# Waits on the Pool engine around the low-part subtractions of the attention values and their 26-row remainders

A Trainium2 kernel in raw Bass, reviewed for correctness before it was run.

## The reference

~~~python
import numpy as np
import jax
import jax.numpy as jnp
def _softmax(x, axis=-1):
    return jax.nn.softmax(x, axis=axis)
def _gelu(x):
    return jax.nn.gelu(x, approximate=True)
def _silu(x):
    return jax.nn.silu(x)
def _sigmoid(x):
    return jax.nn.sigmoid(x)
def _layernorm(x, axis=-1, eps=1e-05):
    m = jnp.mean(x, axis=axis, keepdims=True)
    v = jnp.var(x, axis=axis, keepdims=True)
    return (x - m) / jnp.sqrt(v + eps)
def _scatter_add(tgt, idx, src, axis=0):
    return tgt.at[idx].add(src)
def _segment_sum(src, seg, n):
    return jax.ops.segment_sum(src, seg, n)
kernel_name = 'mk_flamingo_gated_d1_seqx_r4_81bc9b'
def setup_inputs(seed: int=0):
    np.random.seed(seed)
    _w = jnp.asarray
    def _rec_inputs():
        import jax
        import jax.numpy as jnp
        _rk = jax.random.key(seed)
        x = 7.22e-05 + 1 * jax.random.normal(jax.random.fold_in(_rk, 1), (4, 1024, 256), jnp.float32)
        _lenS = 1024 - jax.random.randint(jax.random.fold_in(_rk, 7), (4,), 0, max(1, 1024 // 4) + 1, jnp.int32)
        _lenS2 = 154 - jax.random.randint(jax.random.fold_in(_rk, 8), (4,), 0, max(1, 154 // 4) + 1, jnp.int32)
        _ctx_1024P = jax.random.normal(jax.random.fold_in(_rk, 11), (4, 16, 256), jnp.float32)
        _ctx_1024c = jax.random.dirichlet(jax.random.fold_in(_rk, 511), 0.3 * jnp.ones((16,), jnp.float32), (4, 154))
        _ctx_1024t = jnp.einsum('bsk,bkd->bsd', _ctx_1024c, _ctx_1024P)
        _ctx_1024t = _ctx_1024t * jax.lax.rsqrt(jnp.mean(jnp.square(_ctx_1024t)) + 1e-12) * 0.953939
        ctx_1024 = 2.81802e-05 + 1.00001 * (_ctx_1024t + 0.3 * jax.random.normal(jax.random.fold_in(_rk, 611), (4, 154, 256), jnp.float32))
        _g = jax.random.normal(jax.random.fold_in(_rk, 9001), (2, 1), jnp.float32)
        _g = jnp.sign(_g) * jnp.maximum(jnp.abs(_g), 1.0) + (_g == 0) * 1.0
        g_xattn = _g[0]
        g_ffn = _g[1]
        return (x, ctx_1024, g_xattn, g_ffn)
    x, ctx_1024, g_xattn, g_ffn = _rec_inputs()
    def _L0_xattn_setup():
        import jax, jax.numpy as jnp
        import numpy as np
        B, T, S, D = (4, 512, 1024, 256)
        TOP_K = 32
        def _read(query, mem_state, top_k, Wq, bq, Wk, bk, Wv, bv, Wo, bo):
            b, t, d = query.shape
            s = mem_state.shape[1]
            scale = 1.0 / np.sqrt(d)
            q = query @ Wq.T + bq
            k = mem_state @ Wk.T + bk
            v = mem_state @ Wv.T + bv
            scores = jnp.einsum('btd,bsd->bts', q, k) * scale
            if top_k < s:
                vals, idx = jax.lax.top_k(scores, top_k)
                b_ix = jnp.arange(b)[:, None, None]
                t_ix = jnp.arange(t)[None, :, None]
                masked = jnp.full_like(scores, -jnp.inf)
                scores = masked.at[b_ix, t_ix, idx].set(vals)
            attn = jax.nn.softmax(scores, axis=-1)
            ctx = jnp.einsum('bts,bsd->btd', attn, v)
            return ctx @ Wo.T + bo
        key = jax.random.key(seed)
        ks = jax.random.split(key, 12)
        std = 0.02
        inp = {'query': jax.random.normal(ks[0], (B, T, D), dtype=jnp.float32), 'mem_state': jax.random.normal(ks[1], (B, S, D), dtype=jnp.float32), 'top_k': TOP_K, 'Wq': jax.random.normal(ks[2], (D, D), dtype=jnp.float32) * std, 'bq': jnp.zeros((D,), dtype=jnp.float32), 'Wk': jax.random.normal(ks[3], (D, D), dtype=jnp.float32) * std, 'bk': jnp.zeros((D,), dtype=jnp.float32), 'Wv': jax.random.normal(ks[4], (D, D), dtype=jnp.float32) * std, 'bv': jnp.zeros((D,), dtype=jnp.float32), 'Wo': jax.random.normal(ks[5], (D, D), dtype=jnp.float32) * std, 'bo': jnp.zeros((D,), dtype=jnp.float32)}
        return inp
    _L0_xattn_all = _L0_xattn_setup()
    _L0_xattn_in = {k: v for k, v in _L0_xattn_all.items() if k in ('Wq', 'bq', 'Wk', 'bk', 'Wv', 'bv', 'Wo', 'bo')}
    del _L0_xattn_all
    def _L0_ffn_setup():
        import jax, jax.numpy as jnp
        import numpy as np
        HIDDEN = 256
        INTER = 1024
        key = jax.random.key(seed)
        k1, k2, k3, k4, k5 = jax.random.split(key, 5)
        hidden_states = jax.random.normal(k1, (4, 512, HIDDEN), dtype=jnp.float32)
        W1 = jax.random.normal(k2, (HIDDEN, INTER), dtype=jnp.float32) * (1.0 / np.sqrt(HIDDEN))
        b1 = jax.random.normal(k3, (INTER,), dtype=jnp.float32) * 0.02
        W2 = jax.random.normal(k4, (INTER, HIDDEN), dtype=jnp.float32) * (1.0 / np.sqrt(INTER))
        b2 = jax.random.normal(k5, (HIDDEN,), dtype=jnp.float32) * 0.02
        return {'hidden_states': hidden_states, 'W1': W1, 'b1': b1, 'W2': W2, 'b2': b2}
    _L0_ffn_all = _L0_ffn_setup()
    _L0_ffn_in = {k: v for k, v in _L0_ffn_all.items() if k in ('W1', 'b1', 'W2', 'b2')}
    del _L0_ffn_all
    return {'x': x, 'ctx_1024': ctx_1024, 'g_xattn': g_xattn, 'g_ffn': g_ffn, 'L0_xattn_Wq': _L0_xattn_in['Wq'], 'L0_xattn_bq': _L0_xattn_in['bq'], 'L0_xattn_Wk': _L0_xattn_in['Wk'], 'L0_xattn_bk': _L0_xattn_in['bk'], 'L0_xattn_Wv': _L0_xattn_in['Wv'], 'L0_xattn_bv': _L0_xattn_in['bv'], 'L0_xattn_Wo': _L0_xattn_in['Wo'], 'L0_xattn_bo': _L0_xattn_in['bo'], 'L0_ffn_W1': _L0_ffn_in['W1'], 'L0_ffn_b1': _L0_ffn_in['b1'], 'L0_ffn_W2': _L0_ffn_in['W2'], 'L0_ffn_b2': _L0_ffn_in['b2']}
def reference(x, ctx_1024, g_xattn, g_ffn, L0_xattn_Wq, L0_xattn_bq, L0_xattn_Wk, L0_xattn_bk, L0_xattn_Wv, L0_xattn_bv, L0_xattn_Wo, L0_xattn_bo, L0_ffn_W1, L0_ffn_b1, L0_ffn_W2, L0_ffn_b2):
    import jax
    import jax.numpy as jnp
    def _L0_xattn_ref(query, mem_state, top_k, Wq, bq, Wk, bk, Wv, bv, Wo, bo):
        import jax, jax.numpy as jnp
        import numpy as np
        B, T, S, D = (4, 512, 1024, 256)
        TOP_K = 32
        def _read(query, mem_state, top_k, Wq, bq, Wk, bk, Wv, bv, Wo, bo):
            b, t, d = query.shape
            s = mem_state.shape[1]
            scale = 1.0 / np.sqrt(d)
            q = query @ Wq.T + bq
            k = mem_state @ Wk.T + bk
            v = mem_state @ Wv.T + bv
            scores = jnp.einsum('btd,bsd->bts', q, k) * scale
            if top_k < s:
                vals, idx = jax.lax.top_k(scores, top_k)
                b_ix = jnp.arange(b)[:, None, None]
                t_ix = jnp.arange(t)[None, :, None]
                masked = jnp.full_like(scores, -jnp.inf)
                scores = masked.at[b_ix, t_ix, idx].set(vals)
            attn = jax.nn.softmax(scores, axis=-1)
            ctx = jnp.einsum('bts,bsd->btd', attn, v)
            return ctx @ Wo.T + bo
        return _read(query, mem_state, top_k, Wq, bq, Wk, bk, Wv, bv, Wo, bo)
    def _L0_ffn_ref(hidden_states, W1, b1, W2, b2):
        import jax, jax.numpy as jnp
        import numpy as np
        HIDDEN = 256
        INTER = 1024
        h = jax.nn.relu(jnp.einsum('bsh,hi->bsi', hidden_states, W1) + b1)
        return jnp.einsum('bsi,ih->bsh', h, W2) + b2
    x = x + jnp.tanh(g_xattn[0]) * _L0_xattn_ref(_layernorm(x, axis=-1), ctx_1024, 32, L0_xattn_Wq, L0_xattn_bq, L0_xattn_Wk, L0_xattn_bk, L0_xattn_Wv, L0_xattn_bv, L0_xattn_Wo, L0_xattn_bo)
    x = x + jnp.tanh(g_ffn[0]) * _L0_ffn_ref(_layernorm(x, axis=-1), L0_ffn_W1, L0_ffn_b1, L0_ffn_W2, L0_ffn_b2)
    return x
_drawn_inputs = setup_inputs
def setup_inputs(seed=0):
    import zlib
    import numpy as np
    out = dict(_drawn_inputs(seed))
    spreads = {'L0_xattn_bq': (0.0, 0.727),
     'L0_xattn_bk': (0.0, 0.8),
     'L0_xattn_bv': (0.0, 0.306),
     'L0_xattn_bo': (0.0, 0.1)}
    factors = {'L0_ffn_b1': 5.14, 'L0_ffn_b2': 3.7}
    for name, (base, spread) in spreads.items():
        noise = np.random.default_rng([zlib.crc32(name.encode()), seed]).standard_normal(out[name].shape)
        drawn = base * np.exp(spread * noise) if base else spread * noise
        out[name] = jnp.asarray(drawn.astype(out[name].dtype))
    for name, factor in factors.items():
        out[name] = (out[name] * factor).astype(out[name].dtype)
    return out
~~~

## The kernel before

This version failed with a data race:

~~~text
RaceCondition: Serialization hazard (Pool instruction with Q7 core 4 reading SBUF partitions 64-79 then Pool instruction with Q7 core 0 reading SBUF partitions 64-79): the earlier instruction is Pool instruction #25 and engine Pool is only synchronized with Pool instructions through #20 when the current instruction issues; two Q7 cores both reading, or both writing, the same 16 SBUF partitions at the same time can corrupt data and hang the Pool engine (seen on trn2 hardware). Make the Pool engine wait for the earlier instruction's completion before it issues the current one.
Earlier instruction:
I-3936 :  PL TensorTensor wait:S[vals_copied]>=2 out=[dt.float32r@vals_lo_set:[[1024, 128], [1, 256]]] in=[dt.float32@values_set:[[1536, 128], [1, 256]], dt.float32r@vals_hi_set:[[1024, 128], [1, 256]]] op=AluOpType.subtract  update:S[vals_lo_made]++1
Current instruction:
I-3937 :  PL TensorTensor out=[dt.float32r@vals_rest_set+65536:[[1024, 32], [1, 256]]] in=[dt.float32@values_set+98560:[[1536, 32], [1, 256]], dt.float32r@vals_rest_set+65536:[[1024, 32], [1, 256]]] op=AluOpType.subtract  update:S[vals_lo_made]++1
~~~

Parts that the change does not touch are left out, as marked.

~~~python
import concourse.bass as bass
from concourse import mybir
from contextlib import ExitStack
B, T, S, D, F = 4, 1024, 154, 256, 1024
P = 128
TILES = 4
GROUP = TILES * P
GROUPS = B * T // GROUP
PER_BATCH = T // GROUP
KD = D // P
KF = F // P
RING = 4
X_RING = 3
LAG = 2
SR = S - P
TOPK = 32
ROUNDS = TOPK // 8
STEPS = 4 * ROUNDS
SCALE = float(D) ** -0.5
EPS = 1e-5
WARM_UPS = 7
TAKEN = -3.4e38
PIECES = [(0, S), (S, B * S)]
def gated_block(nc, x, x_t, w_k, w_q, ctx_t, w_vo, small, w1, w2, out):
    f32, f32r = mybir.dt.float32, mybir.dt.float32r
    ALU, ACT = mybir.AluOpType, mybir.ActivationFunctionType
    stack = ExitStack()
    with stack:
        def sb(name, shape, dt=f32):
            return stack.enter_context(nc.sbuf_tensor(name, shape, dt))
        def bank(name):
            return stack.enter_context(nc.psum_tensor(name, [P, 512], f32))
        def sem(name):
            return stack.enter_context(nc.semaphore(name))
        with ExitStack() as early:
            def sb_early(name, shape, dt=f32):
                return early.enter_context(nc.sbuf_tensor(name, shape, dt))
# ... lines 38 to 49 left out
        w1_in = sb("w1_in", [P, KD, F])
        w2_in = sb("w2_in", [P, KF, D])
        keys_f32 = sb("keys_f32", [P, KD, (B - 1) * S])
        x_ring = sb("x_ring", [P, X_RING, TILES * D])
        small_in = sb("small_in", [P, 2 + KF + 2 * D])
        wk_t, bk = wk_in[:, :, 0:D], wk_in[:, :, D:D + 1]
        wq, bq = wq_in[:, :, 0:D], wq_in[:, :, D:D + 1]
        wv, wo_t, bv = wvo_in[:, :, 0:D], wvo_in[:, :, D:2 * D], wvo_in[:, :, 2 * D:2 * D + 1]
        b1 = small_in[:, 2:2 + KF]
        bo = small_in[:, 2 + KF:2 + KF + D]
        b2 = small_in[:, 2 + KF + D:2 + KF + 2 * D]
        ident = sb("ident", [P, P])
        ones = sb("ones", [P, P])
# ... lines 63 to 78 left out
        w1_lo = sb("w1_lo", [P, KD, F], f32r)
        w2_hi = sb("w2_hi", [P, KF, D], f32r)
        w2_lo = sb("w2_lo", [P, KF, D], f32r)
        b2_pair = sb("b2_pair", [P, 2, D])
        stats1 = sb("stats1", [P, TILES, 6])
# ... lines 84 to 127 left out
        vals_ps_made, vals_copied = sem("vals_ps_made"), sem("vals_copied")
        rest_moved, vals_hi_made, vals_lo_made = sem("rest_moved"), sem("vals_hi_made"), sem("vals_lo_made")
        w1_hi_made, w1_lo_made, w2_hi_made, w2_lo_made = sem("w1_hi_made"), sem("w1_lo_made"), sem("w2_hi_made"), sem("w2_lo_made")
        b2_made = sem("b2_made")
# ... lines 132 to 139 left out
        x2nt_ps_made, x2nt_hi_made, x2nt_lo_made = sem("x2nt_ps_made"), sem("x2nt_hi_made"), sem("x2nt_lo_made")
        z_made, hid_made, hid_hi_made, hid_lo_made = sem("z_made"), sem("hid_made"), sem("hid_hi_made"), sem("hid_lo_made")
        x2b_made, ffn_made, y_made, y_stored = sem("x2b_made"), sem("ffn_made"), sem("y_made"), sem("y_stored")
        block = stack.enter_context(nc.Block())
# ... lines 144 to 192 left out
        def _(pe):
# ... lines 194 to 288 left out
            def attend(a, p):
# ... lines 290 to 292 left out
                else:
                    pe.wait_ge(vals_lo_made, 2 if a < PER_BATCH else 4)
                    if a > 0:
                        pe.wait_ge(x2nt_lo_made, 2 * a)
# ... lines 297 to 316 left out
            def ffn_in(g, c):
                if c == 0:
                    pe.wait_ge(x2nt_lo_made, 2 * g + 2)
                if g == 0 and c == 0:
                    pe.wait_ge(w1_lo_made, KD)
                    pe.wait_ge(vals_copied, B + 2)
                if KF * g + c >= 2:
                    pe.wait_ge(hid_made, KF * g + c - 1)
                hi, lo = x2nt_hi[g % 2], x2nt_lo[g % 2]
                dst = z_ps[c % 2]
# ... lines 327 to 332 left out
            def ffn_out(g, c):
                slot = c % RING
                if c == 0:
                    if g == 0:
                        pe.wait_ge(sbias_made, 2)
                        pe.wait_ge(w2_lo_made, KF)
                    else:
                        pe.wait_ge(y_made, 2 * g)
                pe.wait_ge(hid_hi_made, KF * g + c + 1)
                for j in range(TILES):
                    dst = y_ps[j // 2][:, (j % 2) * D:(j % 2 + 1) * D]
                    rows = slice(j * P, (j + 1) * P)
                    mm(dst, hid_hi[:, slot, rows], w2_hi[:, c, :], start=c == 0 and j % 2 == 0, stop=False, skip_group_check=True)
                    mm(dst, hid_hi[:, slot, rows], w2_lo[:, c, :], start=False, stop=False, skip_group_check=True)
                pe.wait_ge(hid_lo_made, KF * g + c + 1)
                for j in range(TILES):
                    dst = y_ps[j // 2][:, (j % 2) * D:(j % 2 + 1) * D]
                    rows = slice(j * P, (j + 1) * P)
                    last = mm(dst, hid_lo[:, slot, rows], w2_hi[:, c, :], start=False, stop=c == KF - 1, skip_group_check=True)
                    if c == KF - 1 and j % 2 == 1:
                        last.then_inc(ffn_made, 1)
            warm_up()
# ... lines 355 to 421 left out
        def _(act):
# ... lines 423 to 477 left out
            def w2_to_hi(h):
                act.wait_ge(w2_loaded, 16)
                part = slice(h * KF // 2, (h + 1) * KF // 2)
                func(w2_hi[:, part, :], w2_in[:, part, :], ACT.Copy).then_inc(w2_hi_made, 1)
            def first_xt_to_hi(p):
# ... lines 483 to 514 left out
            def relu(g, c):
                act.wait_ge(z_made, KF * g + c + 1)
                if KF * g + c >= RING:
                    act.wait_ge(hid_lo_made, KF * g + c - RING + 1)
                func(hid_hi[:, c % RING, :], z_ps[c % 2][:], ACT.Relu, bias=b1[:, c:c + 1]).then_inc(hid_hi_made, 1)
                func(hid[:, c % RING, :], z_ps[c % 2][:], ACT.Relu, bias=b1[:, c:c + 1]).then_inc(hid_made, 1)
# ... lines 521 to 594 left out
                    dve.wait_ge(wq_step, k + 1)
                    nc.vector.bn_aggr(wq_mean[:, k, :], wq_stats[:, k, :]).then_inc(wq_step, 1)
                for k in range(KD):
                    dve.wait_ge(wq_step, KD + k + 1)
                    nc.vector.tensor_scalar(wq[:, k, :], wq[:, k, :], wq_mean[:, k, 0:1], None, ALU.subtract).then_inc(wq_step, 1)
            def first_keys_to_lo():
                for m in range(KD):
                    dve.wait_ge(keys_hi_made, m + 1)
                    nc.vector.tensor_tensor(keys[:, m, S:2 * S], key_ps[0][m][:, 0:S], keys[:, m, 0:S], ALU.subtract).then_inc(keys_lo_made, 1)
            def stats_x(n):
                dve.wait_ge(x_loaded, 16 * (n + 1))
                if n >= 2:
                    dve.wait_ge(norm1_step, 2 * (n - 1))
                for j in range(TILES):
                    nc.vector.bn_stats(stats1[:, j, :], x_ring[:, n % X_RING, j * D:(j + 1) * D]).then_inc(stats1_step, 1)
                for j in range(TILES):
                    dve.wait_ge(stats1_step, 2 * TILES * n + j + 1)
                    nc.vector.bn_aggr(mv1[n % 2][:, j, :], stats1[:, j, :]).then_inc(stats1_step, 1)
            def first_xt_to_lo(p):
                dve.wait_ge(first_xt_hi_made, p + 1)
                rows = slice(2 * p * P, 2 * (p + 1) * P)
                nc.vector.tensor_tensor(xt_lo[:, :, rows], xt_in[:, :, rows], xt_hi[:, :, rows],
                                        ALU.subtract).then_inc(first_xt_lo_made, 1)
            def scale_scores(a, p):
                at = (a // PER_BATCH) * S
                dve.wait_ge(scores_made, 2 * a + p + 1)
                if p == 0:
                    dve.wait_ge(norm1_step, 2 * (a + 1))
                rstd = norm1[a % 2][:, 1, :]
                for t in range(2):
                    j = 2 * p + t
                    if a > 0:
                        dve.wait_ge(probs_made, TILES * (a - 1) + j + 1)
                    nc.vector.scalar_tensor_tensor(score[:, j, :], sc_ps[t][:, S:2 * S], rstd[:, j:j + 1],
                                                   score_bias[:, at:at + S], ALU.mult, ALU.add).then_inc(scaled_part, 1)
                for t in range(2):
                    j = 2 * p + t
                    dve.wait_ge(scaled_part, TILES * a + j + 1)
                    nc.vector.scalar_tensor_tensor(score[:, j, :], sc_ps[t][:, 0:S], rstd[:, j:j + 1],
                                                   score[:, j, :], ALU.mult, ALU.add).then_inc(scaled_made, 1)
            def topk_round(a, p, r):
                done = (2 * a + p) * STEPS + 4 * r
                for t in range(2):
                    j = 2 * p + t
                    if r == 0:
                        dve.wait_ge(scaled_made, TILES * a + j + 1)
                    else:
                        dve.wait_ge(topk_step, done - 1 + t)
                    nc.vector.max(top[:, j, 8 * r:8 * r + 8], score[:, j, :] if r == 0 else left[:, j, :]).then_inc(topk_step, 1)
                for t in range(2):
                    j = 2 * p + t
                    dve.wait_ge(topk_step, done + 1 + t)
                    nc.vector.match_replace(left[:, j, :], top[:, j, 8 * r:8 * r + 8], score[:, j, :] if r == 0 else left[:, j, :],
                                            TAKEN).then_inc(topk_step, 1)
            def pick(a, p):
                for t in range(2):
                    j = 2 * p + t
                    dve.wait_ge(topk_step, (2 * a + p) * STEPS + STEPS - 1 + t)
                    dve.wait_ge(probs_made, TILES * a + j + 1)
                    nc.vector.scalar_tensor_tensor(picked[:, j, 0:S], left[:, j, :], TAKEN, probs[:, j, :], ALU.is_equal, ALU.mult,
                                                   accum_out=denom[:, j:j + 1]).then_inc(picked_made, 1)
                dve.wait_ge(picked_made, TILES * a + 2 * p + 2)
                nc.vector.reciprocal(inv_denom[:, 2 * p:2 * p + 2], denom[:, 2 * p:2 * p + 2]).then_inc(inv_made, 1)
            def pt_to_lo(a, p):
                dve.wait_ge(pt_hi_made, 2 * a + p + 1)
                nc.vector.tensor_tensor(pt_lo[:], pt_ps[:, 0:2 * P], pt_hi[:, 0, :], ALU.subtract).then_inc(pt_lo_made, 1)
                nc.vector.tensor_tensor(pt_hi[32:64, 1, :], pt_ps[32:64, 2 * P:4 * P], pt_hi[32:64, 1, :],
                                        ALU.subtract).then_inc(pt_lo_made, 1)
            def residual(a, p):
                dve.wait_ge(att_made, 2 * a + p + 1)
                dve.wait_ge(inv_made, 2 * a + p + 1)
                if a >= 2:
                    dve.wait_ge(y_stored, 32 * (a - 1))
                if a >= 1:
                    dve.wait_ge(x2n_made, TILES * (a - 1) + 2 * p + 2)
                for t in range(2):
                    j = 2 * p + t
                    nc.vector.scalar_tensor_tensor(x2[a % 2][:, j, :], att_ps[:, t * D:(t + 1) * D], inv_denom[:, j:j + 1],
                                                   x_ring[:, a % X_RING, j * D:(j + 1) * D], ALU.mult, ALU.add).then_inc(x2_made, 1)
                for t in range(2):
                    j = 2 * p + t
                    dve.wait_ge(x2_made, TILES * a + j + 1)
                    nc.vector.bn_stats(stats2[:, j, :], x2[a % 2][:, j, :]).then_inc(stats2_step, 1)
                for t in range(2):
                    j = 2 * p + t
                    dve.wait_ge(stats2_step, 2 * TILES * a + 4 * p + t + 1)
                    nc.vector.bn_aggr(mv2[:, j, :], stats2[:, j, :]).then_inc(stats2_step, 1)
            def x2nt_to_lo(a, p):
                dve.wait_ge(x2nt_hi_made, 2 * a + p + 1)
                cols = slice(2 * p * P, 2 * (p + 1) * P)
                nc.vector.tensor_tensor(x2nt_lo[a % 2][:, :, cols], xn_ps[p][:].rearrange("p (k c) -> p k c", k=KD),
                                        x2nt_hi[a % 2][:, :, cols], ALU.subtract).then_inc(x2nt_lo_made, 1)
            def output(g, p):
                dve.wait_ge(ffn_made, 2 * g + p + 1)
                dve.wait_ge(x2b_made, 2 * g + p + 1)
                rows = x2[g % 2][:, 2 * p:2 * p + 2, :]
                nc.vector.scalar_tensor_tensor(rows, y_ps[p][:].rearrange("p (j d) -> p j d", j=2), tanh_g[:, 1:2], rows,
                                               ALU.mult, ALU.add).then_inc(y_made, 1)
            prepare_keys()
            first_xt_to_lo(0)
            stats_x(0)
            first_keys_to_lo()
            first_xt_to_lo(1)
            dve.wait_ge(sbias_made, 1)
            scale_scores(0, 0)
            for r in range(ROUNDS):
                topk_round(0, 0, r)
            pick(0, 0)
            scale_scores(0, 1)
            topk_round(0, 1, 0)
            topk_round(0, 1, 1)
            pt_to_lo(0, 0)
            topk_round(0, 1, 2)
            topk_round(0, 1, 3)
            residual(0, 0)
            pick(0, 1)
            stats_x(1)
            pt_to_lo(0, 1)
            stats_x(2)
            residual(0, 1)
            scale_scores(1, 0)
            x2nt_to_lo(0, 0)
            topk_round(1, 0, 0)
            topk_round(1, 0, 1)
            x2nt_to_lo(0, 1)
            topk_round(1, 0, 2)
            dve.wait_ge(sbias_made, 2)
            for g in range(GROUPS):
                a, n = g + 1, g + 2
                has_a, has_n = a < GROUPS, n < GROUPS
                if g > 0:
                    output(g - 1, 0)
                    output(g - 1, 1)
                if has_a:
                    topk_round(a, 0, 3)
                    pick(a, 0)
                    scale_scores(a, 1)
                    topk_round(a, 1, 0)
                    topk_round(a, 1, 1)
                    pt_to_lo(a, 0)
                    topk_round(a, 1, 2)
                    topk_round(a, 1, 3)
                    residual(a, 0)
                    pick(a, 1)
                if has_n:
                    scale_scores(n, 0)
                    topk_round(n, 0, 0)
                if has_a:
                    pt_to_lo(a, 1)
                if has_n:
                    topk_round(n, 0, 1)
                if has_a:
                    x2nt_to_lo(a, 0)
                    residual(a, 1)
                if n + 1 < GROUPS:
                    stats_x(n + 1)
                if has_a:
                    x2nt_to_lo(a, 1)
                if has_n:
                    topk_round(n, 0, 2)
            output(GROUPS - 1, 0)
            output(GROUPS - 1, 1)
        @block.gpsimd
        def _(pool):
            def prepare():
                nc.gpsimd.memset(ident[:], 0.0).then_inc(pool_zeroed, 1)
                nc.gpsimd.memset(first_rest[:], 0.0).then_inc(pool_zeroed, 1)
                nc.gpsimd.memset(other_rest[:], 0.0).then_inc(pool_zeroed, 1)
                nc.gpsimd.memset(picked[:], 0.0).then_inc(pool_zeroed, 1)
                pool.wait_ge(pool_zeroed, 4)
                nc.gpsimd.affine_select(out=ident[:], in_=ident[:], compare_op=ALU.not_equal, fill=1.0, base=0,
                                        pattern=[[-1, P]], channel_multiplier=1).then_inc(consts_made, 1)
            def stack_first_rest():
                pool.wait_ge(ctx_loaded[0], 16)
                for r in range(3):
                    for k in range(KD):
                        last = nc.gpsimd.tensor_copy(first_rest[:, k, 32 * r:32 * r + SR], ctx_in[:, k, P:S])
                    last.then_inc(rest_made, 1)
            def place_other_rests():
                pool.wait_ge(ctx_loaded[1], 16)
                for k in range(KD):
                    last = nc.gpsimd.tensor_copy(other_rest[:, k, 0:32 * (B - 1)].rearrange("p (b s) -> p b s", s=32)[:, :, 0:SR],
                                                 ctx_in[:, k, S:B * S].rearrange("p (b s) -> p b s", s=S)[:, :, P:S])
                last.then_inc(rest_made, 1)
            def other_keys_to_lo():
                pool.wait_ge(keys_copied, KD)
                pool.wait_ge(keys_hi_made, 2 * KD)
                nc.gpsimd.tensor_tensor(keys_by_batch[:, :, 1:B, 1, :], keys_f32[:].rearrange("p k (b s) -> p k b s", s=S),
                                        keys_by_batch[:, :, 1:B, 0, :], ALU.subtract).then_inc(other_keys_lo_made, 1)
            def scale_bo():
                pool.wait_ge(tanh_made, 1)
                nc.gpsimd.tensor_scalar(vo_part[:, 1, :], bo, tanh_g[:, 0:1], 1.0, ALU.mult, ALU.mult).then_inc(bo_scaled, 1)
            def add_value_bias():
                pool.wait_ge(bo_scaled, 1)
                pool.wait_ge(bv_scaled, 1)
                nc.gpsimd.tensor_tensor(vo_bias[:], vo_part[:, 0, :], vo_part[:, 1, :], ALU.add).then_inc(vo_bias_made, 1)
            def first_values_to_lo():
                pool.wait_ge(vals_hi_made, 2)
                pool.wait_ge(vals_copied, 2)
                nc.gpsimd.tensor_tensor(vals_lo[:, 0, :], values[:, 0, :], vals_hi[:, 0, :], ALU.subtract).then_inc(vals_lo_made, 1)
                nc.gpsimd.tensor_tensor(vals_rest[64:96, 0, :], values[64:96, 1, :], vals_rest[64:96, 0, :],
                                        ALU.subtract).then_inc(vals_lo_made, 1)
            def other_values_to_lo():
                pool.wait_ge(vals_hi_made, B + 1)
                pool.wait_ge(vals_copied, B + 1)
                nc.gpsimd.tensor_tensor(vals_lo[:, 1:B, :], values[:, 2:B + 1, :], vals_hi[:, 1:B, :],
                                        ALU.subtract).then_inc(vals_lo_made, 1)
            def other_rests_to_lo():
                pool.wait_ge(vals_hi_made, B + 2)
                nc.gpsimd.tensor_tensor(vals_rest[64:96, 1:B, :], stacked[64:96], vals_rest[64:96, 1:B, :],
                                        ALU.subtract).then_inc(vals_lo_made, 1)
            def w1_to_lo(k):
                pool.wait_ge(w1_hi_made, k + 1)
                nc.gpsimd.tensor_tensor(w1_lo[:, k, :], w1_in[:, k, :], w1_hi[:, k, :], ALU.subtract).then_inc(w1_lo_made, 1)
            def w2_to_lo(h):
                pool.wait_ge(w2_hi_made, h + 1)
                for c in range(h * KF // 2, (h + 1) * KF // 2, 2):
                    nc.gpsimd.tensor_tensor(w2_lo[:, c:c + 2, :], w2_in[:, c:c + 2, :], w2_hi[:, c:c + 2, :],
                                            ALU.subtract).then_inc(w2_lo_made, 2)
            def scale_b2():
                pool.wait_ge(tanh_made, 1)
                for t in range(2):
                    nc.gpsimd.tensor_scalar(b2_pair[:, t, :], b2, tanh_g[:, 1:2], 1.0, ALU.mult, ALU.mult).then_inc(b2_made, 1)
            def xt_to_lo(n, k):
                pool.wait_ge(xt_hi_made, n)
                nc.gpsimd.tensor_tensor(xt_lo[:, k, :], xt_in[:, k, :], xt_hi[:, k, :], ALU.subtract).then_inc(xt_lo_made, 1)
            def rstd_x(n):
                if n == 0:
                    pool.wait_ge(neg_half_made, 1)
                pool.wait_ge(stats1_step, 2 * TILES * (n + 1))
                if n >= 2:
                    pool.wait_ge(scaled_made, TILES * (n - 1))
                norm = norm1[n % 2]
                nc.gpsimd.tensor_scalar(norm[:, 0, :], mv1[n % 2][:, :, 1], EPS, 1.0, ALU.add, ALU.mult).then_inc(norm1_step, 1)
                pool.wait_ge(norm1_step, 2 * n + 1)
                nc.gpsimd.tensor_tensor(norm[:, 1, :], norm[:, 0, :], neg_half[:], ALU.pow).then_inc(norm1_step, 1)
            def normalise_x2(a, p):
                cols = slice(2 * p, 2 * p + 2)
                pool.wait_ge(stats2_step, 2 * TILES * a + 4 * p + 4)
                nc.gpsimd.tensor_scalar(norm2[:, 0, cols], mv2[:, cols, 1], EPS, 1.0, ALU.add, ALU.mult).then_inc(norm2_step, 1)
                nc.gpsimd.tensor_scalar(norm2[:, 1, cols], mv2[:, cols, 0], -1.0, 0.0, ALU.mult, ALU.add).then_inc(norm2_step, 1)
                pool.wait_ge(norm2_step, 6 * a + 3 * p + 1)
                nc.gpsimd.tensor_tensor(norm2[:, 2, cols], norm2[:, 0, cols], neg_half[:, 0:2], ALU.pow).then_inc(norm2_step, 1)
                pool.wait_ge(norm2_step, 6 * a + 3 * p + 3)
                if a > 0:
                    pool.wait_ge(x2nt_ps_made, 2 * (a - 1) + p + 1)
                for t in range(2):
                    j = 2 * p + t
                    nc.gpsimd.tensor_scalar(x2n[:, j, :], x2[a % 2][:, j, :], norm2[:, 1, j:j + 1], norm2[:, 2, j:j + 1],
                                            ALU.add, ALU.mult).then_inc(x2n_made, 1)
            def add_b2(a, p):
                if a == 0 and p == 0:
                    pool.wait_ge(b2_made, 2)
                pool.wait_ge(x2n_made, TILES * a + 2 * p + 2)
                rows = x2[a % 2][:, 2 * p:2 * p + 2, :]
                nc.gpsimd.tensor_tensor(rows, rows, b2_pair[:], ALU.add).then_inc(x2b_made, 1)
            def hid_to_lo(g, c):
                pool.wait_ge(hid_hi_made, KF * g + c + 1)
                pool.wait_ge(hid_made, KF * g + c + 1)
                slot = c % RING
                nc.gpsimd.tensor_tensor(hid_lo[:, slot, :], hid[:, slot, :], hid_hi[:, slot, :], ALU.subtract).then_inc(hid_lo_made, 1)
            prepare()
            rstd_x(0)
            stack_first_rest()
            scale_bo()
            add_value_bias()
            place_other_rests()
            scale_b2()
            first_values_to_lo()
            w1_to_lo(0)
            w1_to_lo(1)
            xt_to_lo(1, 0)
            xt_to_lo(1, 1)
            normalise_x2(0, 0)
            rstd_x(1)
            w2_to_lo(0)
            normalise_x2(0, 1)
            w2_to_lo(1)
            rstd_x(2)
            other_keys_to_lo()
            for g in range(GROUPS):
                a, n = g + 1, g + 2
                has_a, has_n = a < GROUPS, n < GROUPS
                hid_to_lo(g, 0)
                hid_to_lo(g, 1)
                if has_n:
                    xt_to_lo(n, 0)
                hid_to_lo(g, 2)
                if has_n:
                    xt_to_lo(n, 1)
                if g == 0:
                    add_b2(0, 0)
                    add_b2(0, 1)
                hid_to_lo(g, 3)
                if has_a:
                    normalise_x2(a, 0)
                hid_to_lo(g, 4)
                if g == 0:
                    other_values_to_lo()
                hid_to_lo(g, 5)
                if has_a:
                    add_b2(a, 0)
                    normalise_x2(a, 1)
                hid_to_lo(g, 6)
                hid_to_lo(g, 7)
                if n + 1 < GROUPS:
                    rstd_x(n + 1)
                if g == 0:
                    other_rests_to_lo()
                if has_a:
                    add_b2(a, 1)
def kernel(x, ctx_1024, g_xattn, g_ffn, L0_xattn_Wq, L0_xattn_bq, L0_xattn_Wk, L0_xattn_bk, L0_xattn_Wv, L0_xattn_bv,
           L0_xattn_Wo, L0_xattn_bo, L0_ffn_W1, L0_ffn_b1, L0_ffn_W2, L0_ffn_b2):
    import numpy as np
    import concourse.bacc as bacc
    from concourse.bass_utils import run_bass_kernel_spmd
    def by_partition(a):
        a = np.asarray(a)
        return a.reshape(-1, P, a.shape[-1]).transpose(1, 0, 2)
    def column(v):
        return by_partition(np.asarray(v)[:, None])
    def everywhere(v):
        v = np.asarray(v)
        return np.broadcast_to(v, (P, v.size))
    ctx_rows = np.asarray(ctx_1024).reshape(B * S, D)
    arrays = {
        "x": np.asarray(x).reshape(GROUPS, P, TILES * D),
        "x_t": np.asarray(x).reshape(GROUPS, P, TILES, KD, P).transpose(0, 4, 3, 2, 1).reshape(GROUPS, P, KD, GROUP),
        "w_k": np.concatenate([by_partition(np.asarray(L0_xattn_Wk).T), column(L0_xattn_bk)], axis=2),
        "w_q": np.concatenate([by_partition(L0_xattn_Wq), column(L0_xattn_bq)], axis=2),
        "ctx_t": by_partition(ctx_rows.T),
        "w_vo": np.concatenate([by_partition(L0_xattn_Wv), by_partition(np.asarray(L0_xattn_Wo).T), column(L0_xattn_bv)], axis=2),
        "small": np.concatenate([everywhere(g_xattn), everywhere(g_ffn), np.asarray(L0_ffn_b1).reshape(KF, P).T,
                                 everywhere(L0_xattn_bo), everywhere(L0_ffn_b2)], axis=1),
        "w1": by_partition(L0_ffn_W1),
        "w2": by_partition(L0_ffn_W2),
    }
    arrays = {k: np.ascontiguousarray(v) for k, v in arrays.items()}
    nc = bacc.Bacc("TRN2", target_bir_lowering=False, num_devices=1)
    args = [nc.dram_tensor(k, v.shape, mybir.dt.float32, kind="ExternalInput").ap() for k, v in arrays.items()]
    out = nc.dram_tensor("out", (GROUPS, P, TILES * D), mybir.dt.float32, kind="ExternalOutput").ap()
    gated_block(nc, *args, out)
    r = run_bass_kernel_spmd(nc, [arrays], core_ids=[0])
    return r.results[0]["out"].reshape(B, T, D)
~~~

## The change

The kernel splits the projected values into high and low float32r parts. Pool makes the low parts, and two of its subtractions run only on partitions 64 to 95, where a stacked copy of each batch's remaining rows lives. Pool numbers its Q7 cores from an instruction's first partition, so those two instructions use cores 0 and 1 on partitions that full-height instructions give to cores 4 and 5. The change makes Pool wait for its own completions before and after each of the two, so that no two cores serve the same partitions at once.

~~~diff
--- before.py
+++ after.py
@@ -791,19 +791,23 @@
             def first_values_to_lo():
                 pool.wait_ge(vals_hi_made, 2)
                 pool.wait_ge(vals_copied, 2)
                 nc.gpsimd.tensor_tensor(vals_lo[:, 0, :], values[:, 0, :], vals_hi[:, 0, :], ALU.subtract).then_inc(vals_lo_made, 1)
+                pool.wait_ge(vals_lo_made, 1)
                 nc.gpsimd.tensor_tensor(vals_rest[64:96, 0, :], values[64:96, 1, :], vals_rest[64:96, 0, :],
                                         ALU.subtract).then_inc(vals_lo_made, 1)
+                pool.wait_ge(vals_lo_made, 2)
             def other_values_to_lo():
                 pool.wait_ge(vals_hi_made, B + 1)
                 pool.wait_ge(vals_copied, B + 1)
                 nc.gpsimd.tensor_tensor(vals_lo[:, 1:B, :], values[:, 2:B + 1, :], vals_hi[:, 1:B, :],
                                         ALU.subtract).then_inc(vals_lo_made, 1)
             def other_rests_to_lo():
                 pool.wait_ge(vals_hi_made, B + 2)
+                pool.wait_ge(hid_lo_made, KF)
                 nc.gpsimd.tensor_tensor(vals_rest[64:96, 1:B, :], stacked[64:96], vals_rest[64:96, 1:B, :],
                                         ALU.subtract).then_inc(vals_lo_made, 1)
+                pool.wait_ge(vals_lo_made, 4)
             def w1_to_lo(k):
                 pool.wait_ge(w1_hi_made, k + 1)
                 nc.gpsimd.tensor_tensor(w1_lo[:, k, :], w1_in[:, k, :], w1_hi[:, k, :], ALU.subtract).then_inc(w1_lo_made, 1)
             def w2_to_lo(h):
~~~

## The check

The check is the build for the chip, then a run in the instruction-level simulator with its race detector on. The run must end, and the outputs must be finite and agree with the reference within bounds. The ways it can end:

A. it passes
B. a data race: two accesses to the same memory (SBUF, PSUM or DRAM) that nothing orders, a PSUM bank conflict among them
C. a semaphore race: a wait that different increments can meet, or an increment or clear that is not ordered with a wait and can change what the wait sees
D. deadlock or hang: instructions wait on each other for ever, whether the build finds the cycle, the simulator stops, or the run times out
E. NaN or inf turns up in an output or on the way
F. wrong values: finite, but they differ from the reference by more than the check allows
G. a read of memory that was never written or still holds another tile's data, or an access out of bounds
H. the build refuses the kernel: no space, an operand or instruction that the hardware rules do not allow, or a check of the builder such as low-precision accumulation
I. the chip stops the program with an error

## The review, before the run

**Rule at stake.** By the tool's message, a Pool instruction on `[64:96]` has core 0 on partitions 64-79, while a 128-partition instruction has core 4 there. The Trainium skill's GPSIMD Engine Reference says consecutive Pool instructions do not act as a barrier between the cores. Each `[64:96]` instruction therefore needs a completed wait on the last Pool instruction before it, and another before the next one. The Pool block has two such instructions: the second in `first_values_to_lo` and the one in `other_rests_to_lo`.

**First site.** `vals_lo[:, 0, :]` raises `vals_lo_made` to 1, and `pool.wait_ge(vals_lo_made, 1)` follows it directly. An instruction completes only when all eight cores have finished, so this wait also covers the unsynchronised Pool work before it (`place_other_rests`, `scale_b2`). The `[64:96]` subtraction raises the count to 2, and `pool.wait_ge(vals_lo_made, 2)` stands before `w1_to_lo(0)`. Both sides are closed.

**Second site, trailing side.** `other_values_to_lo` brings the count to 3 and `other_rests_to_lo` brings it to 4. `pool.wait_ge(vals_lo_made, 4)` then stands before `add_b2(1, 1)`. This side is closed.

**Second site, leading side.** This place deserves the least trust. The new wait is `pool.wait_ge(hid_lo_made, KF)`, which is met when `hid_to_lo(0, 7)` completes. But `hid_to_lo(0, 7)` is not the last Pool instruction before this point. At g = 0 the loop issues:
- `hid_to_lo(g, 7)`, which takes `hid_lo_made` to 8;
- `if n + 1 < GROUPS: rstd_x(n + 1)`, which is `rstd_x(3)` since n = 2 and GROUPS = 8;
- `other_rests_to_lo()`.

`rstd_x(3)` issues two 128-partition instructions. The `tensor_scalar` takes `norm1_step` to 7, and `pool.wait_ge(norm1_step, 2 * n + 1)` waits for it. The `ALU.pow` instruction takes `norm1_step` to 8, and Pool does not wait for that. The pow reads `norm[:, 0, :]` and `neg_half[:]`, with core 4 on partitions 64-79. The next Pool instruction reads `stacked[64:96]` and `vals_rest[64:96, 1:B, :]` with core 0 on the same partitions. Their writes clash in the same way.

**Could another wait order it indirectly?**
- `vals_hi_made >= B + 2` would have to follow something that waited for `norm1_step >= 8`.
- The visible waiters for that value are `scale_scores(3, 0)` and `stats_x(5)`, both on DVE.
- `scale_scores(3, 0)` runs in DVE's trip g = 1, after `residual(2, 0)`.
- That residual needs `attend(2, 0)`, which waits for `vals_lo_made` 4, the result of this very subtraction.
- If `vals_hi_made` depended on that chain, the kernel would deadlock. `stats_x(5)` comes later still.
- No Pool instruction stands between the pow and the subtraction to carry the order.

The detector judges by synchronised instruction number, as in "only synchronized with Pool instructions through #20". A short pow does not escape it. The same report should appear with this pair. A wait on `norm1_step >= 8`, or moving the call ahead of `rstd_x`, would close it.

**Checked and found safe.**
- Semaphores: only Pool raises `vals_lo_made`, in program order, to 1, 2, 3 and 4. PE's thresholds `2 if a < PER_BATCH else 4` still match.
- Deadlock: the new waits are on increments of Pool instructions already issued, so they add no cycle.
- `hid_lo_made` reaches exactly 8 in trip 0, so `KF` is reachable.
- Other Pool instructions all start at partition 0 with full height.
- Shapes, dtypes, indices and numerics are unchanged. The in-place read and write of `vals_rest[64:96]` stays element for element.
- Build: only waits were added.

Chances: A 5%, B 89%, C 1%, D 1%, E 0.5%, F 1.5%, G 1%, H 0.5%, I 0.5%.

Forecast: B.

## The result

The version failed with a data race.

~~~text
RaceCondition: Single-core race (core 0)
WRITE(stats1) without proper synchronization with prior op READ(stats1) which is DVE instruction #78, but this WRITE is only synchronized with DVE instructions through #77.
Prior Instruction I-2785 : DVE BNStatsAggregate wait:S[stats1_step]>=9 out=[dt.float32@mv1_1_set:[[8, 128], [1, 2]]] in=[dt.float32@stats1_set:[[24, 128], [1, 6]]]  update:S[stats1_step]++1
Current Instruction I-2797 : DVE BNStats wait:S[norm1_step]>=2 out=[dt.float32@stats1_set:[[24, 128], [1, 6]]] in=[dt.float32@x_ring_set+2048:[[3072, 128], [1, 256]]]  update:S[stats1_step]++1
~~~

## The repair

A later version passed the same check. Against the failing version:

~~~diff
--- before.py
+++ after.py
@@ -597,18 +597,20 @@
                 for k in range(KD):
                     dve.wait_ge(wq_step, KD + k + 1)
                     nc.vector.tensor_scalar(wq[:, k, :], wq[:, k, :], wq_mean[:, k, 0:1], None, ALU.subtract).then_inc(wq_step, 1)
             def first_keys_to_lo():
                 for m in range(KD):
                     dve.wait_ge(keys_hi_made, m + 1)
                     nc.vector.tensor_tensor(keys[:, m, S:2 * S], key_ps[0][m][:, 0:S], keys[:, m, 0:S], ALU.subtract).then_inc(keys_lo_made, 1)
             def stats_x(n):
                 dve.wait_ge(x_loaded, 16 * (n + 1))
+                if n >= 1:
+                    dve.wait_ge(stats1_step, 2 * TILES * n)
                 if n >= 2:
                     dve.wait_ge(norm1_step, 2 * (n - 1))
                 for j in range(TILES):
                     nc.vector.bn_stats(stats1[:, j, :], x_ring[:, n % X_RING, j * D:(j + 1) * D]).then_inc(stats1_step, 1)
                 for j in range(TILES):
                     dve.wait_ge(stats1_step, 2 * TILES * n + j + 1)
                     nc.vector.bn_aggr(mv1[n % 2][:, j, :], stats1[:, j, :]).then_inc(stats1_step, 1)
             def first_xt_to_lo(p):
                 dve.wait_ge(first_xt_hi_made, p + 1)
@@ -895,22 +897,22 @@
                 hid_to_lo(g, 4)
                 if g == 0:
                     other_values_to_lo()
                 hid_to_lo(g, 5)
                 if has_a:
                     add_b2(a, 0)
                     normalise_x2(a, 1)
                 hid_to_lo(g, 6)
                 hid_to_lo(g, 7)
+                if g == 0:
+                    other_rests_to_lo()
                 if n + 1 < GROUPS:
                     rstd_x(n + 1)
-                if g == 0:
-                    other_rests_to_lo()
                 if has_a:
                     add_b2(a, 1)
 def kernel(x, ctx_1024, g_xattn, g_ffn, L0_xattn_Wq, L0_xattn_bq, L0_xattn_Wk, L0_xattn_bk, L0_xattn_Wv, L0_xattn_bv,
            L0_xattn_Wo, L0_xattn_bo, L0_ffn_W1, L0_ffn_b1, L0_ffn_W2, L0_ffn_b2):
     import numpy as np
     import concourse.bacc as bacc
     from concourse.bass_utils import run_bass_kernel_spmd
     def by_partition(a):
         a = np.asarray(a)
~~~

## Which parts matter

Each of these was run through the same check:

- only the part of the repair at lines 606 to 606 (from `if n >= 2:`) of the failing version: failed with a data race ("RaceCondition: Serialization hazard (Pool instruction with Q7 core 4 reading SBUF partitions 64-79 then Pool instruction with Q7 core 0 reading SBUF partitions 64-79): the earlier instruction is Pool instruction #75 and engine Pool is only synchronized with Pool instructions through #74 when the current instruction issues; two Q7 cores both reading, or both writing, the same 16 SBUF partitions at the same time can corrupt data and hang the Pool engine (seen on trn2 hardware). Make the Pool engine wait for the earlier instruction's completion before it is")
- only the part of the repair at lines 904 to 907 (from `if n + 1 < GROUPS:`) of the failing version: failed with a data race, as before

## Why

**The reported fault.** It lies in `stats_x`, which the change does not touch. `stats1` is a single buffer, `sb("stats1", [P, TILES, 6])`, used on every call, while its results go to the two buffers `mv1[n % 2]`. The only wait about earlier calls is `dve.wait_ge(norm1_step, 2 * (n - 1))`, which suits a buffer that comes back after two calls.

The trips can be counted from the message.
- The prior instruction waits for `S[stats1_step]>=9` and writes `mv1_1_set`. Since 2·4·n + j + 1 = 9, it is the `bn_aggr` of `stats_x(1)`, j = 0.
- The current one waits for `S[norm1_step]>=2` and reads `x_ring_set+2048`. Since 2·(n − 1) = 2 and 2·TILES·D = 2048, it is the `bn_stats` of `stats_x(2)`, and its `stats1` address has no offset, so j = 0.

In `stats_x(1)` four `bn_stats` take `stats1_step` from 8 to 12, and four `bn_aggr` take it to 16. The last `bn_aggr` waits for 12, which orders DVE behind the fourth `bn_stats`. That instruction stands directly before #78, so it is #77. No DVE wait covers #78 onward.

Between the two calls stands only `pt_to_lo(0, 1)`, which waits on `pt_hi_made`. The wait on `norm1_step` 2 is met by `rstd_x(0)`, which waited for `stats1_step` 8, so it covers call 0 alone. The write to `stats1[:, 0, :]` is therefore ordered through #77, as the tool says.

The printed code orders the other calls. `scale_scores(0, 0)` waits for `norm1_step` 2 before `stats_x(1)`. In trip g, `scale_scores(g + 2, 0)` waits for `rstd_x(g + 2)` before `stats_x(g + 3)`.

**A second fault.** `rstd_x(3)` ends with a full-height pow, followed by the `[64:96]` subtraction of `other_rests_to_lo()` without a wait for the pow. Count on from the first report, where `vals_lo[:, 0, :]` is #25:
- the two w1 subtractions are #27 and #28;
- the prelude ends at #49 with `other_keys_to_lo`;
- `hid_to_lo(0, 7)` is #73;
- `rstd_x(3)` is #74 and #75.

The part run names #75, synchronised through #74, which is this pair.

**Why `stats1` is reported first.** Pool runs `rstd_x(2)` before the g loop, and it waits for `stats1_step` 24. So `stats_x(2)` has finished before `other_rests_to_lo` can start.

**The repair.** `dve.wait_ge(stats1_step, 2 * TILES * n)` asks for 16 at n = 2, the completion of all eight instructions of `stats_x(1)`. That is a real order and a cure. The wait concerns DVE's own earlier instructions, so it cannot deadlock. By the orders above it is redundant at n = 1 and n ≥ 3 (not run).

Moving `other_rests_to_lo()` ahead of `rstd_x(n + 1)` makes `hid_to_lo(0, 7)` the last Pool instruction before it. The existing wait for `hid_lo_made` 8 covers that one. The wait for `vals_lo_made` 4 then stands before `rstd_x(3)`. This too is a cure.

The runs show both parts are needed. The DVE wait alone leaves the Pool hazard, and the move alone fails "as before". Of the two parts, only the DVE wait removes the reported race.

**Not settled.** No run removes the waits of the change one by one. That each is needed rests on the tool's rule.

## On a chip

For `stats1`, nothing shown measures a Vector write overtaking an earlier read; five Vector instructions (three `bn_aggr`, two in `pt_to_lo`) stand between #78 and the write, and the Trainium skill calls that engine a strict FIFO, so harm looks unlikely, though that is inference. The second fault is graver: the tool message says such a core clash can corrupt data and hang the Pool engine and was seen on trn2 hardware.

## The review in hindsight

The letter was right, and the place named is a real fault: the part run with only the DVE wait reports #75 as the earlier instruction, with Pool synchronised only through #74; these are the pow and the `tensor_scalar` of `rstd_x(3)`. The step that found it was listing the Pool instructions between `hid_to_lo(0, 7)` and `other_rests_to_lo()`.

It was not the fault reported here. "The same report should appear with this pair" assumed that no other race came earlier. The section on safe places turned to the changed lines and Pool, and DVE's buffers were not gone through, although `stats_x` is printed in full. The review even used `stats_x(5)` as a waiter on `norm1_step` without asking what that wait protects.

Two lines would have pointed to it: `stats1[:, j, :]` has no `n % 2` where `mv1[n % 2]` has one, and the calls run `stats_x(1)`, `pt_to_lo(0, 1)`, `stats_x(2)`. With `norm1_step` 2 meaning only `stats1_step` 8, that wait leaves call 1's reads uncovered; the lines that raise `pt_hi_made` are left out of the print.

## What to carry to other kernels

When a fix removes the race a tool reported, go through the untouched code as well: the earlier report says nothing about races that come after it. For each buffer compare its depth with the distance its wait assumes, and check scratch written on every call separately from the double-buffered result beside it. When a wait is meant to cover all earlier compute instructions of an engine, find the instruction directly before the guarded one and check that the semaphore and the count waited on are those of that instruction's completion.
